# A change to a kernel

A Trainium2 kernel in Tile. Each change is traced through the code before it is run; then its result is given, and at the end why.

## The inputs

From the reference program:

~~~python
kernel_name = 'mk_conv_preact_d4_conv_nchw96_5e53a9'
~~~

The reference program's inputs, by name, type and shape:

~~~text
x: float32 [8, 96, 64, 64]
L0_conv_in_proj_w: float32 [384, 96]
L0_conv_conv_w: float32 [192, 1, 4]
L0_conv_conv_b: float32 [192]
L0_conv_x_proj_w: float32 [38, 192]
L0_conv_dt_proj_w: float32 [192, 6]
L0_conv_dt_proj_b: float32 [192]
L0_conv_A_log: float32 [192, 16]
L0_conv_D: float32 [192]
L0_conv_out_proj_w: float32 [96, 192]
L1_conv_w1: float32 [2, 4, 24, 24]
L1_conv_b1: float32 [2, 4, 24]
L1_conv_proj_w: float32 [96, 96]
L1_conv_proj_b: float32 [96]
L1_conv_bn_gamma: float32 [96]
L1_conv_bn_beta: float32 [96]
L2_conv_in_proj_w: float32 [384, 96]
L2_conv_off1_w: float32 [192, 192, 3, 3]
L2_conv_off1_b: float32 [192]
L2_conv_bn_gamma: float32 [192]
L2_conv_bn_beta: float32 [192]
L2_conv_bn_mean: float32 [192]
L2_conv_bn_var: float32 [192]
L2_conv_off2_w: float32 [2, 192, 1, 1]
L2_conv_x_proj_weight: float32 [4, 38, 192]
L2_conv_dt_projs_weight: float32 [4, 192, 6]
L2_conv_dt_projs_bias: float32 [4, 192]
L2_conv_A_logs: float32 [768, 16]
L2_conv_Ds: float32 [768]
L2_conv_ln_gamma: float32 [192]
L2_conv_ln_beta: float32 [192]
L2_conv_out_proj_w: float32 [96, 192]
L3_conv_weight: float32 [96, 96, 3, 3]
L3_conv_bias: float32 [96]
L3_conv_offset_w: float32 [18, 96, 3, 3]
L3_conv_offset_b: float32 [18]
L3_conv_mask_w: float32 [9, 96, 3, 3]
L3_conv_mask_b: float32 [9]
~~~

## The kernel

This version passes the check below. Parts that the changes do not touch are left out, as marked.

~~~python
import math
from contextlib import ExitStack
import numpy as np
import concourse.bass as bass
import concourse.tile as tile
from concourse import mybir
F32 = mybir.dt.float32
BF16 = mybir.dt.bfloat16
I32 = mybir.dt.int32
AF = mybir.ActivationFunctionType
ALU = mybir.AluOpType
PSUM = bass.MemoryType.PSUM
DRAM = bass.MemoryType.DRAM
NB = 8
CH = 96
IH = IW = 64
NP = IH * IW
NW = 512
NC = NP // NW
DI = 192
# ... lines 21 to 24 left out
GC2 = 32
HS2 = 4
# ... lines 27 to 34 left out
class Names:
    def __init__(self):
        self.n = 0
    def __call__(self, pool, shape, tag, dtype=F32, **kw):
        self.n += 1
        return pool.tile(list(shape), dtype, tag=tag, name=f"{tag}_{self.n}", **kw)
new = Names()
def shape_constants():
# ... lines 43 to 45 left out
    f["k_mean"] = np.full((HD, HD), 1.0 / DI)
# ... lines 47 to 51 left out
    f["k_rep"] = sel.reshape(LR, 2, 2, 128)
    f["k_one"] = (np.arange(LR) == RK)[:, None]
    red = np.zeros((128, 176))
    for d in range(GC):
        red[d * HS : (d + 1) * HS, 80 + d] = 1.0
# ... lines 57 to 63 stand in the diff
    f["k_fh"] = np.kron(np.eye(2), np.concatenate([c, -s], 1))
    f["k_fw"] = np.concatenate(
        [
            np.concatenate([c[:, :KF], -s[:, :KF]], 1),
            np.concatenate([s[:, :KF], c[:, :KF]], 1),
# ... lines 69 to 82 left out
    f["k_posy"] = (pix // IW)[:, :, None] - 1 + (tap // 3)[None, None, :]
    f["k_posx"] = (pix % IW)[:, :, None] - 1 + (tap % 3)[None, None, :]
# ... lines 85 to 87 left out
def lay_out(i):
# ... lines 89 to 101 left out
    for k in range(4):
        at = slice(24 * k, 24 * k + 24)
# ... lines 104 to 110 left out
    d["l2_wx"] = halves(i[p + "in_proj_w"][:DI])
    d["l2_off1"] = halves(i[p + "off1_w"].transpose(1, 2, 3, 0).reshape(DI, KT, DI))
# ... lines 113 to 121 left out
    d["l2_off2"] = halves(i[p + "off2_w"][:, :, 0, 0].T)
    d["l2_xp"] = halves(i[p + "x_proj_weight"].transpose(2, 0, 1))
    d["l2_dt"] = np.concatenate(
        [i[p + "dt_projs_weight"].transpose(2, 0, 1), i[p + "dt_projs_bias"][None]], 0
    )
# ... lines 127 to 133 stand in the diff
    d["l2_wout"] = halves(i[p + "out_proj_w"].T)
    p = "L3_conv_"
    om = np.concatenate([i[p + "offset_w"], i[p + "mask_w"]], 0)
    d["l3_om"] = om.transpose(1, 2, 3, 0).reshape(CH, KT, 3 * KT)
    d["l3_omb"] = np.concatenate([i[p + "offset_b"], i[p + "mask_b"]], 0)[:, None]
# ... lines 139 to 144 left out
class Shared:
    def __init__(self, ctx, tc, ins):
# ... lines 147 to 149 left out
        self.ident = self.load("k_ident")
# ... lines 151 to 162 left out
    def stats_tile(self, layer):
        return new(self.pool, [CH, NB, 2], f"stats{layer}")
    def rsqrt(self, out, var, pool, tag):
        n = var.shape[1]
        ve = new(pool, [CH, n], f"{tag}_ve")
        self.nc.vector.tensor_scalar(ve, var, EPS, None, ALU.add)
        self.nc.gpsimd.tensor_tensor(
            out, ve, self.mhalf[:CH, :].to_broadcast([CH, n]), ALU.pow
        )
    def group_stats(self, out, bns, pool, psum, tag):
        nc = self.nc
        mv = new(pool, [CH, 2], "gs_mv")
        nc.vector.bn_aggr(mv, bns)
# ... lines 176 to 179 left out
        nc.vector.tensor_tensor(d, mv[:, 0:1], out[:, 0:1], ALU.subtract)
        v = new(pool, [CH, 1], "gs_v")
        nc.vector.scalar_tensor_tensor(v, d, d, mv[:, 1:2], ALU.mult, ALU.add)
# ... lines 183 to 185 left out
    def image_stats(self, out, img, pool, psum, tag):
        bns = new(pool, [CH, NC, 6], "im_bns")
        for c in range(NC):
            self.nc.vector.bn_stats(bns[:, c, :], img[:, c * NW : (c + 1) * NW])
        self.group_stats(out, bns, pool, psum, tag)
    def normalise(self, out, img, st):
        self.nc.vector.tensor_scalar(
            out, img, st[:, 0:1], st[:, 1:2], ALU.subtract, ALU.mult
        )
LOG_EXP = "natural_log_exp_and_others"
EXP_TANH = "exp_and_others"
# ... lines 197 to 203 stand in the diff
    def __init__(self, S):
        self.S, self.plan = S, {}
    def at(self, t, what, run):
        self.plan.setdefault(t, {}).setdefault(what, []).append(run)
    def side(self, t, what):
        for run in self.plan.get(t, {}).get(what, ()):
            run()
    def run(self, order):
        with self.S.tc.manual_schedule():
            for t in range(min(self.plan), max(self.plan) + 1):
                for what in order:
                    self.side(t, what)
# ... lines 216 to 218 left out
class Slots(Plan):
    def __init__(self, S, consts, pool, psd, red, gc, ahead, spread):
        super().__init__(S)
        self.pool, self.psd, self.gc, self.ahead, self.spread = pool, psd, gc, ahead, spread
        self.red = S.load(red, consts)
        self.consts = consts
        self.minus = new(consts, [128, 1], "minus")
        S.nc.vector.memset(self.minus, -1.0)
# ... lines 227 to 229 left out
    def negative_exp(self, name):
        a = self.S.load(name, self.consts)
        flat = a.rearrange("p k g -> p (k g)") if len(a.shape) == 3 else a
        self.S.nc.scalar.activation(flat, flat, AF.Exp)
        self.S.nc.vector.tensor_scalar(flat, flat, -1.0, -1e-20, ALU.mult, ALU.min)
        return a
    def run(self):
        ts = list(self.plan) + [t + d for t in self.groups for d in (-self.ahead, 1)]
        with self.S.tc.manual_schedule():
            for t in range(min(ts), max(ts) + 1):
                self.slot(t)
    def slot(self, t):
        nc, G = self.S.nc, self.groups.get
        g = G(t + self.ahead)
        if g and g.part:
            g.dd = G(t + self.ahead - 1).dd
        elif g:
            g.dd = new(self.pool, [128, 2, NW], "dd", bufs=self.spread)
# ... lines 248 to 284 left out
        for engine in ("dve", "sp", "end"):
            self.side(t, engine)
    def total(self, g):
        y, first, last = g.y()
# ... lines 289 to 296 left out
    def steps(self, T, out, f, pre, u, reset):
        nc, S, st = self.S.nc, self.S, {}
        def first(h):
            def pe():
                st["p"] = pre(h)
            def act():
                if h == 0:
                    st["e"] = new(f, [HD, 2, NW], "sp_e")
                    st["m"] = new(f, [HD, 2, NW], "sp_m")
                nc.scalar.activation(st["e"][:, h, :], st["p"], AF.Abs)
                nc.scalar.activation(st["m"][:, h, :], st["p"], AF.Relu)
            self.at(T - 20 + h, "pe", pe)
            self.at(T - 19 + h, "first", act)
        first(0)
        first(1)
        def exp():
            nc.scalar.activation(st["e"], st["e"], AF.Exp, scale=-1.0)
# ... lines 314 to 319 left out
        def less():
            nc.scalar.activation(st["w"], st["w"], AF.Identity, bias=self.minus[:HD])
        for n, run in enumerate((exp, one, ln, less)):
            self.at(T - 18 + n, "act", run)
        def add():
            nc.gpsimd.tensor_tensor(st["m"], st["m"], st["s"], ALU.add)
        def lost():
            nc.gpsimd.tensor_tensor(st["w"], st["w"], st["e"], ALU.subtract)
        def delta():
            out["d"] = new(f, [HD, 2, 2, NW], "delta", bufs=2)
            nc.gpsimd.tensor_tensor(out["d"][:, :, 0, :], st["m"], st["w"], ALU.subtract)
        def delta_u():
            d = out["d"]
            for uv, dv, ov in u(d[:, :, 0, :], d[:, :, 1, :]):
                nc.gpsimd.tensor_tensor(ov, dv, uv, ALU.mult)
# ... lines 335 to 337 left out
        for n, run in enumerate((add, lost, delta, delta_u)):
            self.at(T - 15 + 2 * n, "pool", run)
class WideSlots(Slots):
    def run(self):
        ts = list(self.plan) + [t + d for t in self.groups for d in (-self.ahead, 4)]
        with self.S.tc.manual_schedule():
            for t in range(min(ts), max(ts) + 1):
                self.slot(t)
    def slot(self, t):
        nc, G = self.S.nc, self.groups.get
        g = G(t + self.ahead)
        if g and g.part:
# ... lines 350 to 376 stand in the diff
        self.side(t, "pe")
        g = G(t - 4)
        if g and g.late:
            self.total(g)
        self.side(t, "act")
# ... lines 382 to 391 stand in the diff
        if g and g.late:
            nc.gpsimd.tensor_tensor(g.dbu, g.h, g.c(), ALU.mult)
        g = G(t - 1)
        if g and not g.late:
            nc.vector.tensor_tensor(g.dbu, g.h, g.c(), ALU.mult)
        for engine in ("dve", "sp", "end"):
            self.side(t, engine)
class GroupStats:
    def __init__(self, S, slots, t, out, bns, pool, psum, tag, nm=None):
        nc, st = S.nc, {}
        def aggregate():
            st["mv"] = mv = new(pool, [CH, 2], "gs_mv")
            nc.vector.bn_aggr(mv, bns())
# ... lines 405 to 409 left out
        def spread():
            mv = st["mv"]
            nc.scalar.copy(out[:, 0:1], st["ps"][:CH, 0:1])
            st["d"] = d = new(pool, [CH, 1], "gs_d")
            nc.scalar.activation(d, mv[:, 0:1], AF.Square, bias=out[:, 0:1], scale=-1.0)
        def variance():
            st["ps"] = new(psum, [128, NW], tag)
            for n, v in enumerate((st["mv"][:, 1:2], st["d"])):
# ... lines 418 to 421 left out
        def root():
            nc.gpsimd.tensor_tensor(out[:, 1:2], st["ve"], S.mhalf[:CH], ALU.pow)
            if nm is not None:
                nc.gpsimd.tensor_tensor(nm, out[:, 0:1], out[:, 1:2], ALU.mult)
        def minus():
            nc.scalar.activation(nm, nm, AF.Copy, scale=-1.0)
        for n, engine, run in (
            (0, "dve", aggregate), (1, "pe", mean), (2, "first", spread), (2, "pe", variance),
            (3, "first", more), (3, "pool", root), (4, "act", minus),
        ):
            if run is not minus or nm is not None:
                slots.at(t + n, engine, run)
# ... lines 434 to 439 left out
def layer0(S, src, dst, st_in, st_out, images):
    tc, nc = S.tc, S.nc
    with ExitStack() as ctx:
        cp = ctx.enter_context(tc.tile_pool(name="l0c", bufs=1))
        fp = ctx.enter_context(tc.tile_pool(name="l0f", bufs=1))
# ... lines 445 to 448 left out
        psa = ctx.enter_context(tc.tile_pool(name="l0p", bufs=1, space=PSUM))
# ... lines 450 to 462 left out
        sl = Slots(S, cp, wp, psd, "k_red", GC, AHEAD, AHEAD + 1)
# ... lines 464 to 466 left out
        def image(b, B0):
# ... lines 468 to 477 left out
            def stats(c):
                def run():
                    nc.vector.bn_stats(
                        im["bns"][:, c, :], im["xn"][:, 3 + c * NW : 3 + (c + 1) * NW]
                    )
# ... lines 483 to 485 left out
                def run():
                    x = im["xn"][:, 3 + c * NW : 3 + (c + 1) * NW]
                    nc.scalar.activation(
                        x, x, AF.Identity, bias=im["nm"], scale=st_in[:, b, 1:2]
                    )
# ... lines 491 to 502 left out
        def chunk(im, b, c, T):
# ... lines 504 to 518 left out
                def run():
                    ch["ps"] = new(psa, [128, NW], "ps_a")
                    nc.tensor.matmul(
                        ch["ps"][:HD, :],
                        win[:, DI + h * HD : DI + (h + 1) * HD],
                        im["xn"][:, at + 3 : at + 3 + NW],
                        start=True,
                        stop=True,
                    )
                return run
            def raw(n):
                def run():
                    if n == 0:
                        ch["raw"] = new(fp, [HD, 4, NW], "raw")
                    nc.scalar.activation(
                        ch["raw"][:, n, :],
                        ch["ps"][:HD, :],
                        AF.Identity,
                        bias=convb[:, n : n + 1] if n < 2 else 0.0,
                    )
# ... lines 539 to 576 left out
                def pe():
                    ch["ps"] = ps = new(psa, [128, NW], "ps_a")
                    nc.tensor.matmul(ps, rep[:, what, s, :], ch["low"], start=True, stop=True)
                def act():
                    if s == 0:
                        ch[name] = new(fp, [128, 2, NW], f"{name}rep", bufs=2)
                    nc.scalar.copy(ch[name][:, s, :], ch["ps"])
# ... lines 584 to 589 left out
            def scan_of(n):
                def scan(i, out, da, dbu):
                    nc.vector.tensor_tensor_scan(
                        out, da, dbu, carry[:, n + i : n + i + 1] if c else 0.0, ALU.mult, ALU.add
                    )
                return scan
            def keep(t, n):
                def run():
                    for i, h in enumerate(sl.groups[t].h):
                        nc.scalar.copy(carry[:, n + i : n + i + 1], h[:, NW - 1 : NW])
                return run
            def y_of(h, g):
                def run():
                    if g == 0:
                        ch["y", h] = new(psy, [128, NW], "ps_y")
                    return ch["y", h][:HD, :], g == 0, g == NG - 1
                return run
            def skip(h):
                def run():
                    if h == 0:
                        ch["yg"] = new(fp, [HD, 2, NW], "yg", bufs=2)
                    nc.vector.scalar_tensor_tensor(
                        ch["yg"][:, h, :], ch["ug"][:, h, :], dcol[:, h : h + 1],
                        ch["y", h][:HD, :], ALU.mult, ALU.add,
                    )
# ... lines 615 to 634 left out
                def run():
                    if h == 0:
                        ch["po"] = new(psk, [128, NW], "ps_k")
                    nc.tensor.matmul(
                        ch["po"][:CH, :], wout[:, h, :], ch["yg"][:, h, :], start=h == 0, stop=h == 1
                    )
                return run
            def add():
                nc.vector.tensor_tensor(ch["xo"], ch["po"][:CH, :], ch["xo"], ALU.add)
                nc.vector.bn_stats(im["obns"][:, c, :], ch["xo"])
            def store():
# ... lines 646 to 661 left out
def layer1(S, src, mid, dst, st_in, st_out, images, finish, between):
    tc, nc = S.tc, S.nc
    with ExitStack() as ctx:
        cp = ctx.enter_context(tc.tile_pool(name="l1c", bufs=1))
# ... lines 666 to 677 left out
        bns = new(cp, [CH, len(images) * NC, 6], "bns")
        kept = {}
        with ctx1:
# ... lines 681 to 687 left out
            def down(im, q):
# ... lines 689 to 710 left out
            def along(im, k0):
# ... lines 712 to 720 left out
                nc.scalar.activation(
# ... lines 722 to 724 left out
                    scale=st_in[:, im["b"], 1:2],
# ... lines 726 to 798 left out
            def store(im):
# ... lines 800 to 805 left out
            def stats(im):
# ... lines 807 to 872 left out
class Finish:
# ... lines 874 to 882 left out
    def store(self, b, at, x):
        self.nc.sync.dma_start(self.dst[b][:, at], x)
ORDER = (0, 2, 1, 3)
PER = 12 * len(ORDER)
BLK = 2 * DI // 128
def weights2(S, cp):
    tc, nc = S.tc, S.nc
    with tc.tile_pool(name="l2s", bufs=4, space=PSUM) as psa:
# ... lines 891 to 920 left out
        with tc.tile_pool(name="l2t", bufs=1, side="right") as tp:
# ... lines 922 to 931 left out
            for n in range(4):
# ... lines 933 to 938 left out
                nc.scalar.copy(flat[:, at], ps[:CH, :432])
# ... lines 940 to 950 left out
            for k in range(4):
# ... lines 952 to 961 left out
                nc.tensor.matmul(ps[:CH, :DI], low, dtw[:RK, k, :], start=True, stop=True)
                nc.vector.tensor_copy(wd[:CH, m, :], ps[:CH, :DI])
# ... lines 964 to 968 left out
def layer2(S, src, dst, st_in, st_out, images, cp, W, ready, finish):
    tc, nc = S.tc, S.nc
    with ExitStack() as ctx:
        psd = ctx.enter_context(tc.tile_pool(name="l2q", bufs=3, space=PSUM))
        psy = ctx.enter_context(tc.tile_pool(name="l2y", bufs=1, space=PSUM))
        psa = ctx.enter_context(tc.tile_pool(name="l2p", bufs=1, space=PSUM))
# ... lines 975 to 979 left out
        )
        fp = ctx.enter_context(tc.tile_pool(name="l2f", bufs=1, reuse_waits="tile"))
        wp = ctx.enter_context(tc.tile_pool(name="l2w", bufs=1, reuse_waits="tile"))
        dp = ctx.enter_context(tc.tile_pool(name="l2d", bufs=2, space=DRAM))
# ... lines 984 to 989 stand in the diff
        def shift(b):
            nc.vector.scalar_tensor_tensor(
                nm[b], st_in[:, b, 0:1], -1.0, st_in[:, b, 1:2], ALU.mult, ALU.mult
            )
# ... lines 994 to 996 left out
        for k in range(3):
            t = new(cp, [CH, 10, IW + 2], f"pad{k}")
            nc.gpsimd.memset(t, 0.0)
            pads.append(t)
        for k in range(2):
            t = new(cp, [CH + 1, NW], f"xs{k}")
            nc.gpsimd.memset(t[CH : CH + 1], 1.0)
            samples.append(t)
        def patches(v, k):
            return v[:, 4 * k : 4 * k + 4, :].rearrange("p h (n w) -> p n h w", w=4)
        def turned(v):
            return v.rearrange("p (n h w) -> p n w h", h=4, w=4)
        def front(ch, b, pad, xs, c, B):
            lo, hi = int(c == 0), 10 - int(c == NC - 1)
            def load():
                ch["x"] = new(fp, [128, 10 * IW], "xl")[:CH]
                r = 8 * c - 1
                nc.sync.dma_start(
                    ch["x"][:, : (hi - lo) * IW], src[b][:, (r + lo) * IW : (r + hi) * IW]
                )
            def normal():
                nc.scalar.activation(
                    pad[:, lo:hi, 1 : IW + 1],
                    ch["x"][:, : (hi - lo) * IW].rearrange("p (h w) -> p h w", w=IW),
                    AF.Identity,
                    bias=nm[b],
                    scale=st_in[:, b, 1:2],
                )
            def border():
                r = 0 if c == 0 else 9
                nc.gpsimd.memset(pad[:, r, :], 0.0)
            sl.at(B - 100, "sp", load)
            sl.at(B - 89, "act", normal)
            if c in (0, NC - 1):
                sl.at(B - 89, "pool", border)
# ... lines 1032 to 1046 left out
                def run():
                    if m == 0:
                        ch["t"] = new(fp, [HD, 2, NW], "off")
                    nc.scalar.activation(
                        ch["t"][:, m, :], ch["pk"][:HD, :], AF.Identity,
                        bias=sh[:, m : m + 1], scale=sc[:, m : m + 1],
                    )
# ... lines 1054 to 1057 left out
            ):
                k = 0
                for t, taps in slots:
                    sl.at(B + t, "pe", conv(m, k, k + taps))
                    k += taps
                sl.at(B + last, "first", conv_out(m))
# ... lines 1064 to 1066 left out
            sl.at(B - 58, "act", gelu)
            def offset(a):
                def pe():
                    ch["pa"] = new(psa, [128, NW], "ps_a")
                    for h in range(2):
                        nc.tensor.matmul(
                            ch["pa"][:CH, :],
                            off2[:, h, a : a + 1].to_broadcast([HD, CH]),
                            ch["t"][:, h, :],
                            start=h == 0,
                            stop=h == 1,
                        )
                def act():
                    if a == 0:
                        ch["f"] = new(fp, [CH, 2, NW], "fr")
                    nc.scalar.copy(ch["f"][:, a, :], ch["pa"][:CH, :])
                sl.at(B - 56 + a, "pe", pe)
                sl.at(B - 55 + a, "first", act)
# ... lines 1085 to 1088 left out
            def place():
                f = ch["f"]
                nc.scalar.activation(f, f, AF.Identity, bias=sl.half[:CH], scale=0.5)
                nc.scalar.preload_act_table_set(LOG_EXP)
            sl.at(B - 54, "act", tanh)
            sl.at(B - 53, "act", place)
            v = pad[:, 1:10, :]
            fx = lambda: ch["f"][:, 1].rearrange("p (h w) -> p h w", h=8)
            fy = lambda: ch["f"][:, 0].rearrange("p (h w) -> p h w", h=8)
            def lines():
                ch["dx"] = new(fp, [CH, 9, IW], "bl_d")
                nc.gpsimd.tensor_tensor(
                    ch["dx"], v[:, :, 2 : IW + 2], v[:, :, 1 : IW + 1], ALU.subtract
                )
            def part(name, r):
                def run():
# ... lines 1105 to 1132 stand in the diff
                    nc.tensor.matmul(
                        ch["pa"],
                        wuu.rearrange("c m o -> c (m o)")[:, j * 128 : (j + 1) * 128],
                        xs[:CH],
                        start=True,
                        stop=True,
                    )
                def act():
                    if j == 0:
                        ch["u"] = new(fp, [128, BLK, NW], "u")
                    nc.scalar.copy(ch["u"][:, j, :], ch["pa"])
                sl.at(B - 32 + j, "pe", pe)
                sl.at(B - 31 + j, "first", act)
            for j in range(BLK):
                inner(j)
            def both():
                ch["pa"] = new(psa, [128, NW], "ps_a")
                for o in range(2):
                    nc.tensor.matmul(
                        ch["pa"], bc_w[:, o].rearrange("c m s -> c (m s)"),
                        turned(xs[:CH]) if o else xs[:CH], start=o == 0, stop=o == 1,
                    )
            def both_out():
                ch["bc"] = new(fp, [128, 10 * IW], "xl")[:, :NW]
                nc.scalar.copy(ch["bc"], ch["pa"])
# ... lines 1158 to 1181 stand in the diff
                def pe():
                    ch["pa"] = new(psa, [128, NW], "ps_a")
                    for k in range(2):
                        nc.tensor.matmul(
                            ch["pa"][:HD, k * 256 : (k + 1) * 256],
                            win[:, DI + m * HD : DI + (m + 1) * HD],
                            patches(x, k),
                            start=True,
                            stop=True,
                        )
                def act():
                    if m == 0:
                        ch["z"] = new(fp, [HD, 2, NW], "z")
                    nc.scalar.copy(ch["z"][:, m, :], ch["pa"][:HD, :])
                sl.at(T + 3 * m, "pe", pe)
                sl.at(T + 1 + 3 * m, "first", act)
# ... lines 1198 to 1203 left out
        def pair(ch, xs, n, T):
            st, pr = {}, {}
            def first(j):
                def pe():
                    st["p"] = new(psa, [128, NW], "ps_a")
                    at = n * 2 * DI + j * 128
                    nc.tensor.matmul(
                        st["p"],
                        wd.rearrange("c m o -> c (m o)")[:, at : at + 128],
                        turned(xs) if n else xs,
# ... lines 1214 to 1216 left out
                def act():
                    if j == 0:
                        st["e"] = new(fp, [128, BLK, NW], "sp_e")
                        pr["d"] = new(fp, [128, BLK, 2, NW], "delta", bufs=2)
                    nc.scalar.activation(st["e"][:, j, :], st["p"], AF.Abs)
                    nc.scalar.activation(pr["d"][:, j, 0, :], st["p"], AF.Relu)
                sl.at(T - 29 + j, "pe", pe)
                sl.at(T - 28 + j, "first", act)
            def exp():
                nc.scalar.activation(st["e"], st["e"], AF.Exp, scale=-1.0)
            def one():
                st["w"] = new(fp, [128, BLK, NW], "sp_w")
                nc.scalar.activation(st["w"], st["e"], AF.Identity, bias=S.one)
            def ln():
                st["s"] = new(fp, [128, BLK, NW], "sp_s")
                nc.scalar.activation(st["s"], st["w"], AF.Ln)
            def less():
                nc.scalar.activation(st["w"], st["w"], AF.Identity, bias=sl.minus)
            for m, run in enumerate((exp, one, ln, less)):
                sl.at(T - 25 + m, "act", run)
            def block(j):
                e, w, s = (lambda k=k: st[k][:, j, :] for k in "ews")
                d = lambda: pr["d"][:, j, 0, :]
                def add():
                    nc.gpsimd.tensor_tensor(d(), d(), s(), ALU.add)
                def lost():
                    nc.gpsimd.tensor_tensor(w(), w(), e(), ALU.subtract)
                def delta():
                    nc.gpsimd.tensor_tensor(d(), d(), w(), ALU.subtract)
                def delta_u():
                    d, du, u = pr["d"][:, j, 0, :], pr["d"][:, j, 1, :], ch["u"][:, j, :]
                    split = lambda v: v.rearrange("p (n w h) -> p n w h", h=4, w=4)
                    if n:
                        nc.gpsimd.tensor_tensor(split(du), split(d), turned(u), ALU.mult)
                    else:
                        nc.gpsimd.tensor_tensor(du, d, u, ALU.mult)
                def edges():
                    v = pr["d"][:, j, 0, :].rearrange("p (n l) -> p n l", l=16)
                    edge = min(max(DI - j * 128, 0), 128)
                    for lo, hi, at in ((0, edge, 0), (edge, 128, 15)):
                        if lo < hi:
# ... lines 1258 to 1309 stand in the diff
            def spread(name, what, t):
                def run():
                    dr[name] = new(fp, [128, 4, NW], f"{name}rep{(n // 2 + n) % 2}")
                    at = n * 2 * NS + what * NS
                    nc.sync.dma_start(
# ... lines 1315 to 1322 stand in the diff
            spread("c", 1, T + (1 if n % 2 else -5))
            def scan(out, da, dbu):
                way = slice(None, None, -1 if k // 2 else 1)
                nc.vector.tensor_tensor_scan(
                    out[:, way], da[:, way], dbu[:, way], 0.0, ALU.mult, ALU.add
                )
            def y_of(h, e):
                def run():
                    if e == 0:
                        ch["y", h] = new(psy, [128, NW], "ps_y")
                        if n < 2:
                            nc.tensor.matmul(
                                ch["y", h][:HD, :], wds[:, h * HD : (h + 1) * HD], xs[:CH],
                                start=True, stop=False,
                            )
                    return ch["y", h][:HD, :], n >= 2 and e == 0, n < 2 and e == 11
                return run
            def steps_of(h, g):
# ... lines 1341 to 1355 stand in the diff
                    at = 4 * (3 * h + g) + 2 * part
                    sl.groups[T + 12 * h + e] = Group(
                        n=g, a=acol[:, k, at : at + 2], steps=steps_of(h, g), part=part,
# ... lines 1359 to 1365 stand in the diff
                def run():
                    if h == 0:
                        ch["yy"] = new(fp, [HD, 2, NW], "yy")
                    nc.scalar.copy(ch["yy"][:, h, :], turned(ch["y", h][:HD, :]))
                return run
            def columns(h):
                def pe():
                    nc.tensor.matmul(
                        ch["y", h][:HD, :], S.ident[:HD, :HD], ch["yy"][:, h, :],
                        start=False, stop=True,
                    )
                def act():
                    nc.scalar.copy(
                        ch["yy"][:, h, :].rearrange("p (n h w) -> p n h w", h=4, w=4),
                        ch["y", h][:HD, :].rearrange("p (n w h) -> p n h w", w=4, h=4),
                    )
                sl.at(B + 37 + 12 * h, "pe", pe)
                sl.at(B + 37 + 12 * h, "act", act)
            def centred(m):
                def pe():
                    ch["pk"] = new(psa, [128, NW], "ps_a")
                    for h in range(2):
                        nc.tensor.matmul(
                            ch["pk"][:HD, :], centre[:, int(h != m), :], ch["yy"][:, h, :],
                            start=h == 0, stop=h == 1,
                        )
                def act():
                    if m == 0:
                        ch["yc"] = new(fp, [HD, 2, NW], "yc")
                        ch["sq"] = new(fp, [HD, 2, NW], "off")
                    nc.scalar.copy(ch["yc"][:, m, :], ch["pk"][:HD, :])
                    nc.scalar.activation(ch["sq"][:, m, :], ch["pk"][:HD, :], AF.Square)
                sl.at(B + 51 + m, "pe", pe)
                sl.at(B + 52 + m, "first", act)
            def variance():
                ch["pk"] = new(psa, [128, NW], "ps_a")
# ... lines 1402 to 1405 left out
            def root():
                p = ch["pk"][:HD, :]
                nc.scalar.activation(p, p, AF.Ln, bias=S.eps[:HD])
                nc.scalar.activation(p, p, AF.Exp, scale=-0.5)
            def scaled():
                m = ch["pk"][:HD, :].unsqueeze(1).to_broadcast([HD, 2, NW])
                nc.vector.tensor_tensor(ch["yc"], ch["yc"], m, ALU.mult)
            def gated(h):
                y = ch["yc"][:, h, :]
                nc.gpsimd.tensor_tensor(y, y, ch["z"][:, h, :], ALU.mult)
            def residual():
                xo = new(fp, [128, 10 * IW], "xl")[:CH, :NW]
                ch["xo"] = xo.rearrange("c (h w) -> c h w", w=IW)
# ... lines 1419 to 1421 left out
            def out(n):
                if n == 0:
                    ch["pk"] = new(psa, [128, NW], "ps_a")
# ... lines 1425 to 1429 left out
            def plus():
                for k in range(2):
                    nc.tensor.matmul(
                        ch["pk"][:CH, k * 256 : (k + 1) * 256], S.ident[:CH, :CH],
                        patches(ch["xo"], k), start=False, stop=k == 1,
                    )
            def sum_out():
                for k in range(2):
                    nc.scalar.copy(
                        patches(ch["xo"], k),
# ... lines 1440 to 1443 left out
            def stats():
                nc.vector.bn_stats(im["bns"][:, c, :], ch["xo"].rearrange("c h w -> c (h w)"))
            def store():
# ... lines 1447 to 1449 left out
            sl.at(B + 13, "act", rows(0))
            sl.at(B + 25, "act", rows(1))
            for h in range(2):
                columns(h)
                centred(h)
                sl.at(B + 62 + h, "pool", lambda h=h: gated(h))
                sl.at(B + 77 + h, "pe", lambda h=h: out(h))
# ... lines 1457 to 1463 stand in the diff
                GroupStats(S, sl, B + 93, st_out[:, b, :], lambda: im["bns"], fp, psa, "ps_a")
        rest = [(n, b, q) for n, b in enumerate(images[ready:]) for q in range(4)]
        late_bns = [new(fp, [CH, NC, 6], f"lbns{n}") for n in range(len(images) - ready)]
        def piece(n, b, q, m, T0, T):
            p, at = {}, slice(q * 1024, q * 1024 + 1024)
            def load():
                p["y"] = new(wp, [128, 1024], "dbu", bufs=8)
                if m < SPREAD2:
                    p["x"] = new(wp, [128, 1024], "dd", bufs=SPREAD2)
# ... lines 1473 to 1478 left out
            def add():
                y, x = p["y"][:CH], p["x"][:CH]
                nc.vector.tensor_tensor(x, x, y, ALU.add)
                for k in range(2):
                    nc.vector.bn_stats(late_bns[n][:, 2 * q + k, :], x[:, k * NW : (k + 1) * NW])
            sl.at(T0, "sp", load)
            sl.at(T, "act", gelu)
            sl.at(T, "dve", add)
            sl.at(T + 1, "sp", lambda: finish.store(b, at, p["x"][:CH]))
        def tables():
            nc.scalar.preload_act_table_set(LOG_EXP)
        for k, (T0, T) in enumerate(((-92, -62), (-60, -48), (-46, -13))):
            for m, r in enumerate(rest[5 * k : 5 * k + 5 + (k == 2)]):
                piece(*r, m, T0, T)
            if rest:
                sl.at(T, "act", tables)
        for n, b in enumerate(images[ready:]):
            GroupStats(
                S, sl, 48 * n - 3, st_in[:, b, :], lambda n=n: late_bns[n], fp, psa, "ps_a", nm[b]
            )
        for n, b in enumerate(images):
            im = {"bns": new(fp, [CH, NC, 6], f"bns{n % 2}")}
            for c in range(NC):
                i, ch = NC * n + c, {}
                B, pad, xs = PER * i, pads[i % 3], samples[i % 2]
                front(ch, b, pad, xs, c, B)
                for m, k in enumerate(ORDER):
                    T = B + 24 * (m // 2)
                    if m % 2 == 0:
                        pr = pair(ch, xs, m // 2, T)
                    direction(ch, pr, xs, k, m, T)
                gates(ch, pad, B + 50)
                end(ch, im, b, c, B)
        sl.run()
def layer3(S, src, table, dst, st_in, images):
    tc, nc = S.tc, S.nc
    NT = NP // 128
    with ExitStack() as ctx:
        cp = ctx.enter_context(tc.tile_pool(name="l3c", bufs=1))
# ... lines 1518 to 1521 left out
        psa = ctx.enter_context(tc.tile_pool(name="l3p", bufs=1, space=PSUM))
# ... lines 1523 to 1533 left out
        nm = {b: new(cp, [CH, 1], f"nm3_{b}") for b in images}
        for b in images:
            nc.vector.scalar_tensor_tensor(
                nm[b], st_in[:, b, 0:1], -1.0, st_in[:, b, 1:2], ALU.mult, ALU.mult
            )
        xpad = new(cp, [CH, IH + 2, IW + 2], "xpad")
# ... lines 1540 to 1542 left out
        nc.gpsimd.memset(xpad[:, 1 : IH + 1, IW + 1 : IW + 2], 0.0)
        plan = Plan(S)
        def image(b, P, n):
            im = {}
            start = P - (60, 27, 42, 46, 50)[min(n, 4)]
            def load(c):
                def sp():
                    im["x", c] = x = new(wp, [CH, NW], "xl3", bufs=6)
                    nc.sync.dma_start(x, src[b][:, c * NW : (c + 1) * NW])
                def act():
                    x = im["x", c]
                    nc.scalar.activation(
                        x, x, AF.Identity, bias=nm[b], scale=st_in[:, b, 1:2]
                    )
                    nc.scalar.copy(
                        xpad[:, 1 + 8 * c : 9 + 8 * c, 1 : IW + 1],
                        x.rearrange("p (h w) -> p h w", h=8),
                    )
                plan.at(start + (c if n != 1 else 0), "sp", sp)
                plan.at(start + (4 + c if n != 1 else 1 + c), "act", act)
            def turn(c):
                def pe():
                    im["ps"] = ps = new(psu, [128, NW], "ps_u")
                    for j in range(4):
                        nc.tensor.transpose(
                            ps[:, j * CH : (j + 1) * CH],
                            im["x", c][:, j * 128 : (j + 1) * 128],
                            S.ident[:CH, :CH],
                        )
                def act():
                    if c == 0:
                        im["xt"] = new(mp, [128, NT, CH], "xt")
                    nc.scalar.copy(
                        im["xt"][:, 4 * c : 4 * c + 4, :].rearrange("p t c -> p (t c)"),
                        im["ps"][:, : 4 * CH],
                    )
                plan.at(start + (6 + c if n != 1 else 2 + c), "pe", pe)
                plan.at(start + (7 + c if n != 1 else 3 + c), "first", act)
# ... lines 1581 to 1640 left out
            def part(i0, i1):
# ... lines 1642 to 1645 left out
                def axis(a):
# ... lines 1647 to 1649 left out
                        vec.tensor_tensor(p(), at(im["of"])[:, :, a:18:2], at(pos[a]), ALU.add)
                    def clamp():
                        vec.tensor_scalar(cl(), p(), 0.0, IH - 1.5, ALU.max, ALU.min)
                    def whole():
                        vec.tensor_copy(ii(), cl())
# ... lines 1655 to 1660 left out
                    def rest():
# ... lines 1662 to 1666 left out
                    def run():
                        q = s_(f"w{a}{k}")
                        nc.scalar.activation(q, q if k else s_("p"), AF.Abs)
                        nc.scalar.activation(q, q, AF.Relu, bias=S.one, scale=-1.0)
# ... lines 1671 to 1682 left out
                    def run():
                        if "wt" not in im:
                            im["wt"] = new(ip, [128, NT, KT, 4], "wt")
                        vec.tensor_tensor(
                            at(im["wt"])[:, :, :, q], s_(f"w1{q // 2}"), s_(f"w0{q % 2}"), ALU.mult
                        )
# ... lines 1689 to 1713 left out
        def tiles(im, b, P, n):
            flat = table[b].rearrange("n q c -> n (q c)")
            def tile(i):
# ... lines 1717 to 1750 left out
                def turn():
                    st["ps"] = ps = new(pst, [128, 2 * NW], "ps_t")
                    sums = st["s"].rearrange("p k c -> p (k c)")
                    for m, (at, n) in reversed(list(enumerate(blocks))):
                        nc.tensor.transpose(
                            ps[:n, m * 128 : (m + 1) * 128], sums[:, at : at + n], S.ident
                        )
# ... lines 1758 to 1772 left out
            def group(g):
# ... lines 1774 to 1787 left out
                def add():
                    nc.scalar.activation(st["x"], st["po"][:CH, :], AF.Identity, bias=bias)
                def store():
# ... lines 1791 to 1803 left out
def program(tc, ins, out, images=range(NB), layers=(0, 1, 2, 3)):
    images = list(images)
    with ExitStack() as ctx:
        S = Shared(ctx, tc, ins)
# ... lines 1808 to 1813 left out
        held, ready, finish = [], 0, None
        def weights():
            cp = ctx2.enter_context(tc.tile_pool(name="l2c", bufs=1, side="right"))
# ... lines 1817 to 1839 left out
def first_stats(S, src, st, images):
    with S.tc.tile_pool(name="fs", bufs=2) as p, S.tc.tile_pool(name="fp", bufs=2, space=PSUM) as q:
# ... lines 1842 to 1850 left out
    new.n = 0
# ... lines 1852 to 1860 left out
~~~

## The check

Each version is built for the chip and then run in the instruction-level simulator with its race detector on. The run must end, and the outputs must be finite and agree with the reference within bounds. A version can fail by a data race, a semaphore race, a deadlock, NaN or inf, wrong values, a read of memory that it has not written, or a refusal by the build. The simulator fills memory that was never written with NaN and refuses most reads of bytes that still belong to an earlier tile. Tile gives a tile its slot at its first write; tiles of one tag take their slots in the order in which the code first writes them, while other ready work may be reordered; a deadlock over slots is found when the kernel is built. The race detector takes semaphore waits and drains, with what follows from them, as order. Queue order serves between TensorE's matmuls and transposes, except in the row-tile case below; on another engine it does not order a compute instruction's write after an earlier compute instruction's read, whatever the distance. It also counts as data races, when nothing orders them, two engines on one PSUM bank and 32-partition quadrant, reads included; two matmuls from different row tiles of one tiling mode into one bank and quadrant; and two Pool instructions in which different Q7 cores both read or both write the same 16 partitions, the cores being counted from each operand's start partition. A wait on an engine's compute instruction covers its earlier compute instructions. Most reads of SBUF or PSUM bytes last written under another tensor's name are refused, padding included.

## Change 1, to the kernel above

~~~diff
--- before.py
+++ after.py
@@ -57,7 +57,7 @@
     f["k_red"] = red
     red = np.zeros((128, 160))
     for d in range(GC2):
-        red[d::GC2, 64 + d] = 1.0
+        red[d * HS2 : (d + 1) * HS2, 64 + d] = 1.0
     f["k_red2"] = red
     a = 2.0 * np.pi * np.outer(np.arange(64), np.arange(64)) / 64.0
     c, s = np.cos(a) / 8.0, np.sin(a) / 8.0
@@ -127,7 +127,7 @@
     d["l2_alog"] = (
         i[p + "A_logs"]
         .reshape(4, DI // GC2, GC2, HS2, 4)
-        .transpose(3, 2, 0, 1, 4)
+        .transpose(2, 3, 0, 1, 4)
         .reshape(128, 4, 4 * DI // GC2)
     )
     d["l2_d"] = i[p + "Ds"].reshape(4, DI)
@@ -197,7 +197,7 @@
 FAR = 1e25
 AHEAD = 4
 AHEAD2, SPREAD2 = 6, 4
-LATE2 = (15, 18, 20, 38, 40)
+LATE2 = (17, 20, 38)
 def log_exp_tables(S):
     S.tc.keep_in_program_order(S.nc.scalar.preload_act_table_set(LOG_EXP))
 class Plan:
@@ -350,27 +350,22 @@
             g.dd = G(t + self.ahead - 1).dd
         elif g:
             g.dd = new(self.pool, [128, 2, NW], "dd", bufs=self.spread)
-            for p in range(0, 128, self.gc):
-                nc.sync.dma_start(
-                    g.dd[p : p + self.gc].rearrange("p x l -> p (x l)"), g.steps()
-                )
+            nc.sync.dma_start(
+                g.dd.rearrange("p x l -> p (x l)"),
+                g.steps().unsqueeze(1).to_broadcast([self.gc, 128 // self.gc, 2 * NW]),
+            )
         g = G(t + 1)
         if g:
             g.da = new(self.psd, [128, 2, NW], "ps_d")
             for i in range(2):
-                da = g.dbu if g.turn and i else g.da
-                nc.scalar.activation(da[:, i, :], g.dd[:, 0, :], AF.Exp, scale=g.a[:, i : i + 1])
-            if g.turn:
-                g.turn(g.da[:, 1, :])
+                nc.scalar.activation(
+                    g.da[:, i, :], g.dd[:, 0, :], AF.Exp, scale=g.a[:, i : i + 1]
+                )
         self.side(t, "first")
         g = G(t)
         if g:
             g.h = g.dbu if g.late else g.da
-            if g.turn:
-                g.scan(g.h[:, 0, :], g.da[:, 0, :], g.dbu[:, 0, :])
-                g.scan(g.h[:, 1, :], g.dbu[:, 1, :], g.da[:, 1, :])
-            else:
-                g.scan(*(v.rearrange("p i l -> p (i l)") for v in (g.h, g.da, g.dbu)))
+            g.scan(*(v.rearrange("p i l -> p (i l)") for v in (g.h, g.da, g.dbu)))
         g = G(t - 2)
         if g and not g.late:
             self.total(g)
@@ -382,10 +377,8 @@
         g = G(t + 2)
         if g:
             g.dbu = new(self.pool, [128, 2, NW], "dbu", bufs=8)
-            n = 1 if g.turn else 2
             nc.gpsimd.tensor_tensor(
-                g.dbu[:, :n, :], g.dd[:, 1:2, :].to_broadcast([128, n, NW]), g.b()[:, :n, :],
-                ALU.mult,
+                g.dbu, g.dd[:, 1:2, :].to_broadcast([128, 2, NW]), g.b(), ALU.mult
             )
         self.side(t, "pool")
         g = G(t - 2)
@@ -984,6 +977,8 @@
         sl = WideSlots(S, cp, wp, psd, "k_red2", GC2, AHEAD2, SPREAD2)
         log_exp_tables(S)
         acol = sl.negative_exp("l2_alog")
+        minus = new(cp, [CH, CH], "minus_i")
+        nc.vector.tensor_scalar(minus, S.ident[:CH, :CH], -1.0, None, ALU.mult)
         far = new(cp, [128, NW // 16], "far")
         nc.vector.memset(far, FAR)
         nm = {b: new(cp, [CH, 1], f"nm{b}") for b in images}
@@ -1105,28 +1100,47 @@
                     ch[name] = new(fp, [CH, 8, IW], f"bl_{name}")
                     nc.gpsimd.tensor_tensor(ch[name], ch["dx"][:, r : r + 8, :], fx(), ALU.mult)
                 return run
-            def whole(name, r):
-                return lambda: nc.gpsimd.tensor_tensor(
-                    ch[name], ch[name], v[:, r : r + 8, 1 : IW + 1], ALU.add
-                )
-            def between():
-                nc.gpsimd.tensor_tensor(ch["bot"], ch["bot"], ch["top"], ALU.subtract)
+            def between(n):
+                def run():
+                    if n == 0:
+                        ch["pa"] = new(psa, [128, NW], "ps_a")
+                    for sign, corner, rest in ((S.ident, 2, "bot"), (minus, 1, "top")):
+                        nc.tensor.matmul(
+                            ch["pa"][:CH, :],
+                            sign[:CH, :CH],
+                            pad[:, corner : corner + 8, 1 : IW + 1] if n == 0 else ch[rest],
+                            start=n == 0 and corner == 2,
+                            stop=n == 1 and corner == 1,
+                        )
+                return run
+            def between_out():
+                nc.scalar.copy(ch["bot"].rearrange("p h w -> p (h w)"), ch["pa"][:CH, :])
             def down():
                 nc.gpsimd.tensor_tensor(ch["bot"], ch["bot"], fy(), ALU.mult)
-            def sampled():
-                for k in range(2):
-                    nc.gpsimd.tensor_tensor(
-                        xs[:CH, k * 256 : (k + 1) * 256].rearrange("p (n h w) -> p n h w", h=4, w=4),
-                        patches(ch["top"], k),
-                        patches(ch["bot"], k),
-                        ALU.add,
-                    )
-            for t, run in (
-                (-53, lines), (-52, part("top", 0)), (-51, part("bot", 1)),
-                (-50, whole("top", 0)), (-49, whole("bot", 1)), (-48, between),
-                (-47, down), (-46, sampled),
+            def sampled(n):
+                def run():
+                    if n == 0:
+                        ch["pa"] = new(psa, [128, NW], "ps_a")
+                    parts = (pad[:, 1:9, 1 : IW + 1], ch["top"]) if n == 0 else (ch["bot"],)
+                    for k in range(2):
+                        for i, v in enumerate(parts):
+                            nc.tensor.matmul(
+                                ch["pa"][:CH, k * 256 : (k + 1) * 256],
+                                S.ident[:CH, :CH],
+                                patches(v, k),
+                                start=n == 0 and k == 0 and i == 0,
+                                stop=n == 1 and k == 1,
+                            )
+                return run
+            def sampled_out():
+                nc.scalar.copy(xs[:CH], ch["pa"][:CH, :])
+            for t, engine, run in (
+                (-54, "pool", lines), (-52, "pool", part("top", 0)), (-51, "pool", part("bot", 1)),
+                (-50, "pe", between(0)), (-49, "pe", between(1)), (-48, "first", between_out),
+                (-47, "pool", down), (-39, "pe", sampled(0)), (-38, "pe", sampled(1)),
+                (-37, "first", sampled_out),
             ):
-                sl.at(B + t, "pool", run)
+                sl.at(B + t, engine, run)
             def inner(j):
                 def pe():
                     ch["pa"] = new(psa, [128, NW], "ps_a")
@@ -1158,24 +1172,9 @@
             def both_store():
                 ch["rows"] = new(dp, [128, NW], "bcd")
                 nc.sync.dma_start(ch["rows"], ch["bc"])
-            def over():
-                ch["pa"] = new(psa, [128, NW], "ps_a")
-                for k in range(4):
-                    at = slice(k * 128, (k + 1) * 128)
-                    nc.tensor.transpose(ch["pa"][:, at], ch["bc"][:, at], S.ident)
-            def over_out():
-                ch["bt"] = new(fp, [128, 4, 2, HS2], "bt", bufs=2)
-                nc.scalar.copy(
-                    ch["bt"],
-                    ch["pa"].rearrange(
-                        "p (k n o w s q) -> p k n o w s q", k=4, n=2, o=2, w=2, s=HS2
-                    )[:, :, :, 1, 0, :, 3],
-                )
-            sl.at(B - 37, "pe", both)
-            sl.at(B - 36, "first", both_out)
-            sl.at(B - 36, "sp", both_store)
-            sl.at(B - 35, "pe", over)
-            sl.at(B - 34, "first", over_out)
+            sl.at(B - 36, "pe", both)
+            sl.at(B - 35, "first", both_out)
+            sl.at(B - 35, "sp", both_store)
         def gates(ch, pad, T):
             x = pad[:, 1:9, 1 : IW + 1]
             def gate(m):
@@ -1258,52 +1257,10 @@
                             nc.scalar.copy(v[lo:hi, :, at], far[lo:hi])
                 for i, run in enumerate((add, lost, delta, delta_u)):
                     sl.at(T - 22 + BLK * i + j, "pool", run)
-                sl.at(T - (12, 11, 8)[j], "act", edges)
+                sl.at(T - 12 + j, "act", edges)
             for j in range(BLK):
                 first(j)
                 block(j)
-            def rows(q):
-                def pe():
-                    pr["pa"] = new(psa, [128, NW], "ps_a")
-                    for k in range(2):
-                        at = slice((2 * q + k) * 128, (2 * q + k + 1) * 128)
-                        for j in range(1, BLK):
-                            c = k * 256 + (j - 1) * 128
-                            nc.tensor.transpose(
-                                pr["pa"][:, c : c + 128], pr["d"][:, j, 1, at], S.ident
-                            )
-                def act():
-                    if q == 0:
-                        pr["du"] = new(fp, [128, 4, DI], "turned")
-                    v = pr["pa"].rearrange("p (k c) -> p k c", k=2)
-                    nc.scalar.copy(pr["du"][:, 2 * q : 2 * q + 2, :], v[:, :, 64:])
-                sl.at(T - 10 + q, "pe", pe)
-                sl.at(T - 9 + q, "first", act)
-            rows(0)
-            rows(1)
-            def scaled(m):
-                def run():
-                    if m == 0:
-                        pr["prod"] = new(fp, [128, 4, 6, HS2, GC2], "prod")
-                    k, q = m // HS2, m % HS2
-                    nc.scalar.activation(
-                        pr["prod"][:, k, :, q, :],
-                        pr["du"][:, k, :].rearrange("p (g c) -> p g c", c=GC2),
-                        AF.Copy,
-                        scale=ch["bt"][:, k, n, q : q + 1],
-                    )
-                return run
-            m = 0
-            for t, count in (
-                (
-                    (-7, 2), (-4, 2), (-3, 2), (-2, 1), (-1, 1), (0, 1), (2, 1), (3, 3), (4, 1),
-                    (5, 2),
-                ),
-                ((-7, 3), (-6, 3), (-5, 3), (-4, 1), (-3, 1), (-2, 1), (3, 2), (4, 2)),
-            )[n]:
-                for _ in range(count):
-                    sl.at(T + t, "act", scaled(m))
-                    m += 1
             return pr
         def direction(ch, pr, xs, k, n, T):
             dr = {}
@@ -1315,8 +1272,8 @@
                         dr[name].rearrange("p q l -> p (q l)"),
                         ch["rows"][at : at + NS]
                         .rearrange("(s q) l -> s (q l)", q=4)
-                        .unsqueeze(1)
-                        .to_broadcast([HS2, GC2, 4 * NW]),
+                        .unsqueeze(0)
+                        .to_broadcast([GC2, HS2, 4 * NW]),
                     )
                 sl.at(t, "sp", run)
             spread("b", 0, T - (2 if n % 2 else 8))
@@ -1341,15 +1298,6 @@
                 row = (n % 2) * DI + h * HD + g * GC2
                 j, r = row // 128, row % 128
                 return lambda: pr["d"][r : r + GC2, j].rearrange("p x l -> p (x l)")
-            def turn_of(h, g):
-                def run(out):
-                    for k in range(4):
-                        nc.tensor.transpose(
-                            out[:, k * 128 : (k + 1) * 128],
-                            pr["prod"][:, k, 3 * h + g].rearrange("p s c -> p (s c)"),
-                            S.ident,
-                        )
-                return run
             for h in range(2):
                 for i in range(6):
                     part, g, e = i % 2, i // 2, i + 6 * int(h != n % 2)
@@ -1359,7 +1307,6 @@
                         b=lambda p=part: dr["b"][:, 2 * p : 2 * p + 2, :],
                         c=lambda p=part: dr["c"][:, 2 * p : 2 * p + 2, :],
                         y=y_of(h, e), scan=scan, late=24 * (n // 2) + 12 * h + e in LATE2,
-                        turn=turn_of(h, g) if n % 2 and part else None,
                     )
         def end(ch, im, b, c, B):
             def rows(h):
@@ -1457,11 +1404,11 @@
             for t, engine, run in (
                 (54, "pe", variance), (55, "first", root), (56, "dve", scaled),
                 (74, "sp", residual), (78, "pe", plus), (79, "first", sum_out),
-                (79, "dve", stats), (80, "sp", store),
+                (80, "dve", stats), (80, "sp", store),
             ):
                 sl.at(B + t, engine, run)
             if c == NC - 1:
-                GroupStats(S, sl, B + 93, st_out[:, b, :], lambda: im["bns"], fp, psa, "ps_a")
+                GroupStats(S, sl, B + 84, st_out[:, b, :], lambda: im["bns"], fp, psa, "ps_a")
         rest = [(n, b, q) for n, b in enumerate(images[ready:]) for q in range(4)]
         late_bns = [new(fp, [CH, NC, 6], f"lbns{n}") for n in range(len(images) - ready)]
         def piece(n, b, q, m, T0, T):
@@ -1494,7 +1441,7 @@
                 sl.at(T, "act", tables)
         for n, b in enumerate(images[ready:]):
             GroupStats(
-                S, sl, 48 * n - 3, st_in[:, b, :], lambda n=n: late_bns[n], fp, psa, "ps_a", nm[b]
+                S, sl, 48 * n - 1, st_in[:, b, :], lambda n=n: late_bns[n], fp, psa, "ps_a", nm[b]
             )
         for n, b in enumerate(images):
             im = {"bns": new(fp, [CH, NC, 6], f"bns{n % 2}")}
~~~

### Trace

1. The hunks, in order.
- `k_red2`: ones move from rows `d::GC2` to rows `4d..4d+3`.
- `l2_alog`: partition order goes from (s, g) to (g, s).
- `LATE2` becomes (17, 20, 38).
- `WideSlots.slot`: four `dd` loads become one broadcast DMA; the `turn` branches go; `dbu` always gets both halves from Pool.
- New SBUF tile `minus` [96, 96], tag `minus_i`, pool `cp`.
- `front`: `whole`, `between`, `sampled` move from Pool to matmuls into `ps_a` (one PSUM slot) plus ScalarE copies; `lines` moves to B-54.
- `over`, `bt` removed; `both` moves one slot later.
- `pair`: `edges` at T-12+j; `rows`, `scaled`, `turned`, `prod` removed.
- `spread`: broadcast becomes [32, 4, 2048].
- `turn_of` and `turn=` removed.
- `stats` to B+80; the two `GroupStats` start at B+84 and 48n-1.

2. Do the four layouts agree? With p = 4g + s: `k_red2` sums rows 4d..4d+3 into channel d; `transpose(2, 3, 0, 1, 4)` puts g outside s; `spread` repeats the 4 state rows 32 times, so s = p % 4; the `dd` source [32, 4, 1024] repeats row g 4 times, so g = p // 4. All four give the same map.

3. Is the new `dd` DMA legal? The source `pr["d"][r : r + GC2, j]` is SBUF, 32 partitions from r in {0, 32, 64, 96}. Dim 0 carries the partitions, dim 1 has step 0, dim 2 is 1024 contiguous fp32. The Trainium skill, "DMA: Bandwidth & Descriptors", allows a source to repeat, requires each destination element once, and warns of later SBUF dims that step whole partitions. A zero step stays in the row, and the destination [128, 1024] names each element once. Both outer dims, 32 and 128, divide by 16. The pairing of a [128, 1024] destination with a [32, 4, 2048] source stood in the old `spread` as [4, 32, 2048], there from DRAM; how the builder splits the destination for an SBUF source is not printed.

4. Removing `turn`. For odd n and part 1, state 3 now comes from `g.dd[:, 1:2, :]` times `dr["b"][:, 2:4, :]`. `spread("b")` loads all four q rows and `delta_u` writes `d[:, j, 1, :]` for all three blocks, so every byte read has a writer. `da` is fully written by the two Exp calls before the scan. The `Group` definition is left out; groups with even n already received `turn=None`, and no `g.turn` read remains in the printed `slot`.

5. Timing of `delta`. Writers: `delta_u` at T-13+j, `edges` at T-12+j, so T-12, T-11, T-10; each `edges` follows its `delta_u` by one slot. The first `dd` load is for group T at slot T-6. All writes are traced before it.

6. The arithmetic of `between`. n=0: corner 2 (start, +pad rows 2..9), corner 1 (-pad rows 1..8); n=1: +`bot`, -`top`, stop. Old: `v = pad[:, 1:10]`, top = dx·fx + pad[1:9], bot = dx·fx + pad[2:10], result bot - top. Same sum. One bank, 512 columns, partitions 0..95, `start` once. `minus` is written by VectorE from `S.ident` before `sl.run()`. The name is local to `layer2`; `less` uses `sl.minus`, and `GroupStats` has its own `minus`.

7. The written-bits in `sampled`. Order: (n0,k0,pad) start, clears the bank's bits on quadrants 0..2 and writes columns 0..255; (k0,top) adds; (k1,pad) has no start, finds columns 256..511 clear and overwrites; (k1,top) adds; n=1 adds `bot` to each half. The Trainium skill, "PSUM — Partial Sum Buffer", gives this idiom: first flag on the first matmul only, disjoint columns. It holds only if no other start hits the bank between B-39 and B-38, tested in step 8. The moving operand `patches(pad[:, 1:9, 1:65], k)` is [96, 16, 4, 4], 256 columns, SBUF fp32: legal for TensorE, which writes only PSUM here. The columns land in (n h w) order, as the old Pool add wrote them into `xs`. Row 96 of `xs` keeps its ones.

8. The single `ps_a` slot, modulo PER = 48 (allocated at "pe" of slot a, last read at "first" of a+1 unless noted).
- `offset`: -56, -55 → 40, 41.
- `between`: -50 → 46, held to "first" of -48 → 0.
- `sampled`: -39 → 9, held to "first" of -37 → 11.
- `both`: -36 → 12. `inner`: -32..-30 → 16, 17, 18.
- `first`, n=0: -29..-27 → 19, 20, 21; n=1: -5..-3 → 43, 44, 45.
- `gate`: 50, 53 → 2, 5. `centred`: 51, 52 → 3, 4.
- `variance`: 54 → 6, last read by `scaled` at "dve" of 56 → 8.
- `out`: 77 → 29, held to 79 → 31.
- `GroupStats` at B+84: 85, 86 → 37, 38, freed at "first" of 39.
- Late `GroupStats` at 48n-1: `mean` at 0, `variance` at 1, freed at "first" of 2.

`side(t, "first")` runs before `side(t, "pe")`. So `between` (46) follows the last read of `first` (first of 46); `between_out` at first of 0 precedes `mean` at pe of 0; `more` at first of 2 precedes `gate` at pe of 2; `sampled` at 9 follows `scaled` at 8. Slots 47 and 10 have no other allocation. The `conv` slots are partly left out; the ones they may have used are unchanged, and 9..13 formerly held `both` and `over`. Slots 9, 10, 37, 38, 46, 47, 0, 1 cannot be checked against `conv`.

9. The shared key `ch["pa"]`. Between -50 and -48 and between -39 and -37 no other step of the same chunk assigns it: `offset` ends at -55, `both` starts at -36.

10. Lifetimes in SBUF. `top` and `bot` (bufs 1) are read until -39 and -38; the next chunk writes them at -4 and -3. `pads` rotate by 3: pad i is read until B+53, rewritten at B+144-89 = B+55. `xs` is written at -37; the tenant two chunks back was last read by `y_of` at T+0 and T+18-range, about B-96+18, and `first` at B-96-3. `lines` at -54 reads only `pad`, written at -89; `fx` is complete at -53, before `part` at -52. Tag `xl`, modulo 48: `x` 44..7, `bc` 13, `xo` 26..32, with `stats` and `store` both at 80: disjoint.

11. `both_store` at -35 writes DRAM `rows` (bufs 2), first read by `spread` at T-8; Tile records that dependency. `stats` at B+80 precedes `aggregate` at B+84, and `bns` alternates by image.

12. Late statistics. `nm` is finished by `minus` at 48n+3, two slots later than before. Image index m first reads `nm` at 384m-89, far later for m ≥ 1. The last `piece` adds at -13, before `aggregate` at -1.

13. `LATE2` and buffers. A late group keeps h in `dbu` from t-2 to t+4, about 7 slots of `bufs=8`, and frees `ps_d` sooner. The accumulation flags in `y_of` sit at e=0 and e=11; indices 17, 20, 38 are e = 5, 8, 2. A total at t+4 for e=8 lands at e=12, before e=11's total at 13. Fewer late groups leave `ps_d` (3 bufs) with da written at t-1 and last read at t+1, where it is multiplied by c into `dbu`, as for every ordinary group. Space shrinks: `prod`, `turned`, `bt` go, `minus` adds 384 bytes.

14. Weighing. No printed line yields a fault. The riskiest new access is the (k1, pad) matmul in `sampled` without start, closed by `start=n == 0 and k == 0 and i == 0` and the empty slot 10 of step 8. Next is the SBUF-source broadcast DMA, legal by step 3. The residual risks are a build refusal of that DMA and a clash with unprinted `conv` slots. The forecast is a pass.

Verdict before the run: it passes the check (chance of passing: 77 in 100).

### Result

The version passed the check. It also gave the right result on a Trainium2 chip.

## Why change 1 passed

A near version deadlocked:

~~~text
DeadlockException: Deadlock detected!
Tile ps_a_5833_21936 (needed by I-21937, InstMatmult from kernel.py::411) is waiting for a slot of tag 'ps_a' of pool 'l2p' (bufs=1); all of that tag's slots are held by ps_a_5828_21923.
Tile dd_5850_21997 (needed by I-21998, InstDMACopy from kernel.py::353) is waiting for a slot of tag 'dd' of pool 'l2w' (bufs=4); all of that tag's slots are held by dd_5817_21897, dd_5826_21917, dd_5835_21944, dd_5844_21972.
If the tiles on a line above must be live at the same time, raise bufs= for their tag or give some of them another tag.
  line 1804, in kernel: with tile.TileContext(nc) as tc:
~~~

From that version to this one:

~~~diff
--- before.py
+++ after.py
@@ -1409,5 +1409,5 @@
                 sl.at(B + t, engine, run)
             if c == NC - 1:
-                GroupStats(S, sl, B + 93, st_out[:, b, :], lambda: im["bns"], fp, psa, "ps_a")
+                GroupStats(S, sl, B + 84, st_out[:, b, :], lambda: im["bns"], fp, psa, "ps_a")
         rest = [(n, b, q) for n, b in enumerate(images[ready:]) for q in range(4)]
         late_bns = [new(fp, [CH, NC, 6], f"lbns{n}") for n in range(len(images) - ready)]
@@ -1442,5 +1442,5 @@
         for n, b in enumerate(images[ready:]):
             GroupStats(
-                S, sl, 48 * n - 3, st_in[:, b, :], lambda n=n: late_bns[n], fp, psa, "ps_a", nm[b]
+                S, sl, 48 * n - 1, st_in[:, b, :], lambda n=n: late_bns[n], fp, psa, "ps_a", nm[b]
             )
         for n, b in enumerate(images):
~~~

The change adds two long tenancies of the single slot of tag `ps_a` (pool `l2p`, bufs=1). `between(0)` allocates at B-50, `between(1)` accumulates at B-49, and `between_out` reads at "first" of B-48; `sampled` does likewise from B-39 to B-37. With PER = 48, `between` holds the slot from pe of 46 to first of 0, so no other `ps_a` tile may be first written at 47.

The rule comes from the message: a tile waits until the holder of its tag's slot is released. In `GroupStats`, `mean` runs at t+1 and `variance` allocates `new(psum, [128, NW], tag)` at t+2. The near version's `B + 93` and `48 * n - 3` both put these at 46 and 47. The `variance` matmul at 47 then needs the slot that `between` holds until `between_out` in the next slot, while both `GroupStats` calls are registered before the `front` they meet, so `variance` is traced ahead of `between(1)` in slot 47 and `more` ahead of `between_out` in slot 0: the release of the slot stands behind the blocked matmul. The message shows a matmul at line 411 waiting for `ps_a`. The diff removes 7 lines above it, so this is line 418 of the kernel above, the first line inside the loop of `variance`. The holder is named only by number, and the `dd` wait is likely a consequence. Those two lines also stood in the kernel before the change, where `between` ran on Pool and took no `ps_a` slot.

The change moves them to `B + 84` (37, 38) and `48 * n - 1` (0, 1), where "first" precedes "pe" and `between_out` frees the slot first.

The trace in hindsight. Step 8 decided it: its table placed `between` at 46 to 0 and both `GroupStats` at 37, 38 and 0, 1. Step 14 ranked other risks higher.

Step 10 is false in "the tenant two chunks back was last read by `y_of` at T+0 and T+18-range, about B-96+18, and `first` at B-96-3": the groups with e=0 and n<2 stand at T+0 and T+12, and `total` calls `y_of` two slots later, so the last printed read is at B-96+14, still before B-37; the figure B-96-3 for `first` is right. Step 8 is false in "9..13 formerly held `both` and `over`": they were allocated at 11 and 13 and last read at first of 12 and 14. Step 3 mixes two shapes: the `dd` DMA pairs [128, 1024] with [32, 4, 1024], and the old `spread` paired [128, 2048] with [4, 32, 2048].

Step 4 rested on the left-out `Group`, step 8 on the left-out `mean` and `conv` slots. The result settles both doubts of step 14: the SBUF-source broadcast DMA builds and ran correctly on the chip, and `conv` does not clash.

To carry over. When a change makes a one-slot PSUM tag stay held across several schedule slots, list every allocation of that tag modulo the period, including rare per-image steps such as `GroupStats`, and check that none falls between the holder's first write and its last read.
